# A change to a kernel

A Trainium2 kernel in Tile for eight cores. Each change is traced through the code before it is run; then its result is given, and at the end why.

## The inputs

From the reference program:

~~~python
kernel_name = 'mk_perceiver_d1_seqx_r2_6fbb17'
~~~

The reference program's inputs, by name, type and shape, before any split over the cores:

~~~text
x: bfloat16 [4, 128, 512]
ctx_1024: bfloat16 [4, 2048, 512]
L0_xattn_w_proj: bfloat16 [512, 512]
L0_xattn_b_proj: bfloat16 [512]
L0_attn_norm_w: bfloat16 [512]
L0_attn_W_in: bfloat16 [512, 192]
L0_attn_b_in: bfloat16 [192]
L0_attn_W_x: bfloat16 [64, 64]
L0_attn_b_x: bfloat16 [64]
L0_attn_W_dt: bfloat16 [64, 64]
L0_attn_b_dt: bfloat16 [64]
L0_attn_W_out: bfloat16 [64, 512]
L0_attn_b_out: bfloat16 [512]
L0_ffn_gate_w: bfloat16 [8, 512]
L0_ffn_gate_bias: bfloat16 [8]
L0_ffn_w1: bfloat16 [8, 512, 512]
L0_ffn_w3: bfloat16 [8, 512, 512]
L0_ffn_w2: bfloat16 [8, 512, 512]
L0_ffn_sw1: bfloat16 [1024, 512]
L0_ffn_sw3: bfloat16 [1024, 512]
L0_ffn_sw2: bfloat16 [512, 1024]
~~~

## The kernel

This version passes the check below.

~~~python
import concourse.bass as bass
from concourse import mybir
from concourse.masks import make_identity
from concourse.replica_groups import get_cc_xor_peer_info
BF, F32 = mybir.dt.bfloat16, mybir.dt.float32
AF = mybir.ActivationFunctionType
ALU = mybir.AluOpType
G8 = [list(range(8))]
CB = ("core_a", "core_b")
C8 = ("core_a", "core_b", "hbm")
def input_shard_spec():
    return {
        "x": (CB, None, None),
        "ctx_1024": (CB, None, "hbm"),
        "L0_ffn_w1": (C8, None, None),
        "L0_ffn_w3": (C8, None, None),
        "L0_ffn_w2": (C8, None, None),
        "L0_ffn_sw1": ("hbm", None),
        "L0_ffn_sw3": ("hbm", None),
        "L0_ffn_sw2": (None, "hbm"),
    }
def kernel(tc, ins, outs):
    nc = tc.nc
    x, ctx = ins["x"], ins["ctx_1024"]
    pid = nc.partition_id()
    half = pid % 2
    SC = float(32.0 ** -0.5)
    ET = mybir.EngineType
    with tc.sbuf_pool(name="w", bufs=1) as wp, tc.psum_pool(name="psM", bufs=1) as psM, \
            tc.manual_schedule(engines={ET.PE, ET.Activation, ET.DVE, ET.SP}):
        def T(shape, dt, name):
            return wp.tile(shape, dt, name=name)
        xt = T([128, 512], BF, "xt")
        nc.sync.dma_start(out=xt[:], in_=x[0, :, :])
        wxd = T([128, 128], BF, "wxd")
        nc.vector.memset(wxd[:], 0.0)
        nc.scalar.dma_start(out=wxd[0:64, 0:64], in_=ins["L0_attn_W_x"][:, :])
        nc.scalar.dma_start(out=wxd[64:128, 64:128], in_=ins["L0_attn_W_dt"][:, :])
        nw = T([128, 4], BF, "nw")
        nc.scalar.dma_start(out=nw[:], in_=ins["L0_attn_norm_w"][:].rearrange("(c p) -> p c", p=128))
        wg = T([128, 4, 64], BF, "wg")
        nc.scalar.dma_start(out=wg[:], in_=ins["L0_attn_W_in"][:, 128:192].rearrange("(c p) f -> p c f", p=128))
        kT = T([128, 2, 2048], BF, "kT")
        nc.sync.dma_start_transpose(out=kT[:, :, 0:512], in_=ctx[0, 0:512, :])
        ident = T([128, 128], BF, "ident")
        make_identity(nc, ident[:])
        vn = T([128, 16, 256], BF, "vn")
        def vload(p):
            nc.sync.dma_start(out=vn[:, 4 * p:4 * p + 4, :],
                                in_=ctx[0, p * 512:(p + 1) * 512, :].rearrange("(c p) d -> p c d", p=128))
        vload(0)
        winT = T([128, 1, 512], BF, "winT")
        for a, b in ((512, 1024), (1024, 2048)):
            nc.sync.dma_start_transpose(out=kT[:, :, a:b], in_=ctx[0, a:b, :])
            if a == 512:
                nc.sync.dma_start_transpose(out=winT[:], in_=ins["L0_attn_W_in"][:, 0:128])
            vload(a // 512)
        vload(3)
        wpn = T([128, 4, 512], BF, "wpn")
        nc.sync.dma_start(out=wpn[:], in_=ins["L0_xattn_w_proj"][:, :].rearrange("(c p) e -> p c e", p=128))
        wpT = T([128, 4, 512], BF, "wpT")
        wT = {}
        for n in ("sw1", "sw3", "w1", "w3"):
            wT[n] = T([128, 4, 512], BF, n + "T")
            src = ins["L0_ffn_" + n]
            src = src[0, :, :] if n[0] == "w" else src[:, :]
            nc.sync.dma_start_transpose(out=wT[n][:], in_=src)
        wN = {}
        def w2load(n):
            wT[n] = T([128, 4, 512], BF, n + "T")
            wN[n] = T([128, 4, 512], BF, n + "N")
            src = ins["L0_ffn_" + n]
            src = src[0, :, :] if n[0] == "w" else src[:, :]
            if n == "w2":
                nc.vector.memset(wN[n][0:1, 0, 0:1], 0.0)
            nc.sync.dma_start(out=wN[n][:], in_=src.rearrange("(c p) i -> p c i", p=128))
        w2load("sw2")
        wz = T([128, 256], BF, "wz")
        nc.vector.memset(wz[:], 0.0)
        def warm(n, pool, tag):
            wu = pool.tile([128, 256], F32, name="wu", tag=tag)
            for _ in range(n):
                nc.tensor.matmul(wu[:], lhsT=wz[:, 0:128], rhs=wz[:], start=True, stop=True)
        warm(19, psM, "b0")
        qbd = T([128, 2, 4, 128], BF, "qbd")
        nc.vector.memset(qbd[:], 0.0)
        va = T([128, 16, 8, 33], BF, "va")
        nc.vector.memset(va[:, :, :, 32:33], 1.0)
        mh = T([128, 2], F32, "mh")
        nc.vector.memset(mh[:], -0.5)
        pz2 = T([128, 2, 128], BF, "pz2")
        nc.vector.memset(pz2[:], 0.0)
        perm = T([128, 128], BF, "perm")
        identF = T([128, 128], F32, "identF")
        nc.vector.tensor_copy(perm[:, 0:64], ident[:, bass.ds(half * 64, 64)])
        nc.vector.tensor_copy(perm[:, 64:128], ident[:, bass.ds((pid + 1) % 2 * 64, 64)])
        nc.vector.tensor_copy(pz2[:, 0, 0:64], perm[:, 0:64])
        nc.vector.tensor_copy(pz2[:, 1, 64:128], perm[:, 0:64])
        nc.vector.tensor_copy(identF[:], ident[:])
        bhl = T([128, 2, 192], BF, "bhl")
        st = T([128, 6], F32, "st")
        mv = T([128, 2], F32, "mv")
        nc.vector.bn_stats(st[:], xt[:])
        nc.vector.bn_aggr(mv[:], st[:])
        ve = T([128, 1], F32, "ve")
        nc.vector.tensor_scalar(ve[:], mv[:, 1:2], 1e-5, None, ALU.add)
        rs = T([128, 1], F32, "rs")
        nc.gpsimd.tensor_tensor(rs[:], ve[:], mh[:, 0:1], ALU.pow)
        xq = T([128, 256], BF, "xq")
        nc.vector.tensor_scalar(xq[:], xt[:, bass.ds(half * 256, 256)], mv[:, 0:1], rs[:], ALU.subtract, ALU.mult)
        for g in range(2):
            tq = psM.tile([128, 128], BF, name="tq", tag="b%d" % (1 + g))
            nc.tensor.transpose(tq[:], xq[:, g * 128:(g + 1) * 128], ident[:])
            for h in range(4):
                eng = nc.vector.tensor_copy if h % 2 else nc.scalar.copy
                eng(qbd[32 * h:32 * h + 32, g, h, :], tq[32 * h:32 * h + 32, :])
        tx = psM.tile([128, 4, 128], BF, name="tx", tag="b3")
        for c in range(4):
            nc.tensor.transpose(tx[:, c, :], xt[:, c * 128:(c + 1) * 128], ident[:])
        nc.vector.memset(bhl[:], 0.0)
        epsP = T([128, 2], F32, "epsP")
        nc.vector.memset(epsP[:, 0:1], 1e-5)
        nc.vector.memset(epsP[:, 1:2], 1e-13)
        beta = T([128, 1], F32, "beta")
        nc.vector.memset(beta[:], float((1e-5 / 512) ** 0.5))
        bprow = T([128, 512], BF, "bprow")
        nc.vector.memset(bprow[:], 0.0)
        e0 = T([128, 128], BF, "e0")
        nc.vector.memset(e0[:], 0.0)
        nc.vector.memset(e0[0:1, :], 1.0)
        on5 = T([128, 128], BF, "on5")
        nc.vector.memset(on5[:], 1.0 / 512)
        wfc = T([128, 4, 193], BF, "wfc")
        nc.vector.memset(wfc[:, :, 192:193], 1.0 / 512)
        one = T([1, 128], BF, "one")
        nc.vector.memset(one[:], 1.0)
        yT = T([65, 128], BF, "yT")
        nc.vector.memset(yT[64:65, :], 1.0)
        wos = T([65, 2], F32, "wos")
        nc.vector.memset(wos[0:64, 1:2], 0.25)
        nc.vector.memset(wos[64:65, 1:2], 1.0)
        ec = T([128, 8], F32, "ec")
        nc.vector.memset(ec[:], 2.718281828459045)
        bcol = T([128, 4], BF, "bcol")
        nc.gpsimd.dma_start(out=bcol[:], in_=ins["L0_xattn_b_proj"][:].rearrange("(c p) -> p c", p=128))
        gq = nc.gpsimd
        gq.dma_start(out=bprow[0:1, :], in_=ins["L0_xattn_b_proj"][:].rearrange("(o d) -> o d", o=1))
        binu = T([128, 1], BF, "binu")
        gq.dma_start(out=binu[:], in_=ins["L0_attn_b_in"][0:128].rearrange("(p c) -> p c", c=1))
        brw = T([1, 192], BF, "brw")
        gq.dma_start(out=brw[:, 0:64], in_=ins["L0_attn_b_x"][:].rearrange("(o d) -> o d", o=1))
        gq.dma_start(out=brw[:, 64:128], in_=ins["L0_attn_b_dt"][:].rearrange("(o d) -> o d", o=1))
        gq.dma_start(out=brw[:, 128:192], in_=ins["L0_attn_b_in"][128:192].rearrange("(o d) -> o d", o=1))
        wor = T([65, 512], BF, "wor")
        gq.dma_start(out=wor[0:64, :], in_=ins["L0_attn_W_out"][:, :])
        gq.dma_start(out=wor[64:65, :], in_=ins["L0_attn_b_out"][:].rearrange("(o d) -> o d", o=1))
        gwn = T([8, 512], BF, "gwn")
        gq.dma_start(out=gwn[:], in_=ins["L0_ffn_gate_w"][:, :])
        gbb = T([128, 8], BF, "gbb")
        last = gq.dma_start(out=gbb[:], in_=ins["L0_ffn_gate_bias"][:].partition_broadcast(128))
        nc.gpsimd.remote_dma_hostgen_rebase()
        def score(sc, c, g, stop=True):
            nc.tensor.matmul(sc[:, g * 512:(g + 1) * 512], lhsT=kT[:, g, bass.ds(c * 128, 128)],
                             rhs=qbd[:, g, :, :].rearrange("p h t -> p (h t)"), start=True, stop=stop)
        On = T([128, 8, 32], BF, "On")
        rec = T([128, 8, 1], F32, "rec")
        def normalise(O, j):
            hs_ = slice(4 * j, 4 * j + 4)
            nc.vector.tensor_tensor(On[:, hs_, :], O[:, hs_, 0:32], rec[:, hs_, :].to_broadcast([128, 4, 32]), ALU.mult)
        AX = mybir.AxisListType.X
        side = {c: [] for c in range(17)}
        def at(c):
            return lambda f: side[c].append(f)
        mxs = T([128, 2], BF, "mxs")
        flag = T([1, 1], mybir.dt.int32, "flag")
        xT = T([128, 4, 128], BF, "xT")
        def vcopy(p):
            nc.vector.tensor_copy(va[:, 4 * p:4 * p + 4, :, 0:32],
                                  vn[:, 4 * p:4 * p + 4, :].rearrange("p c (h d) -> p c h d", h=8))
        sq = {}
        def squares(p, eng):
            sq[p] = T([128, 2048], BF, "sq%d" % p)
            vv = vn[:, 8 * p:8 * p + 8, :].rearrange("p c d -> p (c d)")
            eng.tensor_tensor(sq[p][:], vv, vv, ALU.mult)
        def halve(a, b, w):
            nc.vector.tensor_tensor(a[:, 0:w], a[:, 0:w], b, ALU.max)
        def vfold(p):
            for w in (1024, 512):
                halve(sq[p], sq[p][:, w:2 * w], w)
        def vjoin():
            halve(sq[1], sq[0][:, 0:512], 512)
            for w in (256, 128):
                halve(sq[1], sq[1][:, w:2 * w], w)
            nc.vector.reduce_max(mxs[:, 0:1], sq[1][:, 0:128], axis=AX)
        wf = T([128, 4, 192], BF, "wf")
        M = T([128, 4, 193], BF, "M")
        psum = {}
        def mblock(kk):
            pm = psM.tile([128, 2, 193], F32, name="pm", tag="b%d" % (2 + kk))
            for k in (2 * kk, 2 * kk + 1):
                for c in range(4):
                    nc.tensor.matmul(pm[:, k % 2, :], lhsT=wpn[:, c, k * 128:(k + 1) * 128], rhs=wfc[:, c, :],
                                     start=(c == 0), stop=(c == 3))
            nc.vector.tensor_copy(M[:, 2 * kk:2 * kk + 2, :], pm[:])
        @at(0)
        def _():
            vcopy(0)
            vcopy(1)
            squares(0, nc.vector)
            squares(1, nc.gpsimd)
            vfold(0)
        @at(2)
        def _():
            pu = psM.tile([128, 4, 128], F32, name="pu", tag="b2")
            for c in range(4):
                nc.tensor.matmul(pu[:, c, :], lhsT=winT[:, 0, c * 128:(c + 1) * 128], rhs=wxd[:], start=True, stop=True)
            nw2 = T([128, 4], F32, "nw2")
            nc.vector.tensor_scalar(nw2[:], nw[:], 0.5, None, ALU.mult)
            nc.vector.tensor_tensor(wf[:, :, 0:64], pu[:, :, 0:64], nw[:].unsqueeze(2).to_broadcast([128, 4, 64]), ALU.mult)
            nc.vector.tensor_tensor(wf[:, :, 64:128], pu[:, :, 64:128], nw2[:].unsqueeze(2).to_broadcast([128, 4, 64]), ALU.mult)
            nc.vector.tensor_tensor(wf[:, :, 128:192], wg[:], nw2[:].unsqueeze(2).to_broadcast([128, 4, 64]), ALU.mult)
            vcopy(2)
        @at(5)
        def _():
            cm = psM.tile([128, 192], F32, name="cm", tag="b1")
            for c in range(4):
                nc.tensor.matmul(cm[:], lhsT=on5[:], rhs=wf[:, c, :], start=(c == 0), stop=(c == 3))
            nc.vector.tensor_tensor(wfc[:, :, 0:192], wf[:], cm[:].unsqueeze(1).to_broadcast([128, 4, 192]), ALU.subtract)
            nc.vector.tensor_tensor(xT[:], tx[:], bcol[:].unsqueeze(2).to_broadcast([128, 4, 128]), ALU.add)
            vcopy(3)
        @at(5)
        def _():
            qs = T([128, 256], BF, "qs")
            nc.vector.tensor_tensor(qs[:], xq[:], xq[:], ALU.mult)
            qn = T([128, 8], F32, "qn")
            nc.vector.tensor_reduce(qn[:], qs[:].rearrange("p (g d) -> p g d", d=32), AX, ALU.add)
            nc.vector.reduce_max(mxs[:, 1:2], qn[:], axis=AX)
        pms = {}
        for u in range(8):
            @at(7 + u)
            def _(u=u):
                kk, k = u // 4, u // 2
                if u % 4 == 0:
                    pms[kk] = psM.tile([128, 2, 193], F32, name="pm", tag="b%d" % (2 + kk))
                for c in (2 * (u % 2), 2 * (u % 2) + 1):
                    nc.tensor.matmul(pms[kk][:, k % 2, :], lhsT=wpn[:, c, k * 128:(k + 1) * 128], rhs=wfc[:, c, :],
                                     start=(c == 0), stop=(c == 3), skip_group_check=True)
                if u % 4 == 3:
                    nc.vector.tensor_copy(M[:, 2 * kk:2 * kk + 2, :], pms[kk][:])
        brow = T([1, 192], F32, "brow")
        gwT = T([128, 4, 8], BF, "gwT")
        @at(8)
        def _():
            bro = psM.tile([128, 128], F32, name="bro", tag="b1")
            nc.tensor.matmul(bro[:], lhsT=binu[:].to_broadcast([128, 128]), rhs=wxd[:], start=True, stop=True)
            nc.vector.tensor_tensor(brow[:, 0:128], bro[0:1, :], brw[:, 0:128], ALU.add)
            nc.gpsimd.tensor_copy(brow[:, 128:192], brw[:, 128:192])
            nc.gpsimd.tensor_scalar(brow[:, 64:192], brow[:, 64:192], 0.5, None, ALU.mult)
            nc.gpsimd.tensor_copy(bhl[0:1, 0, :], brow[:])
            nc.gpsimd.tensor_tensor(bhl[0:1, 1, :], brow[:], bhl[0:1, 0, :], ALU.subtract)
        @at(6)
        def _():
            vfold(1)
            vjoin()
        @at(12)
        def _():
            pg = psM.tile([128, 2, 128], F32, name="pg", tag="b1")
            for j in range(2):
                nc.tensor.matmul(pg[:, j, :], lhsT=mxs[:, j:j + 1].to_broadcast([128, 128]), rhs=ident[:], start=True, stop=True)
            g2 = T([1, 2], F32, "g2")
            nc.vector.reduce_max(g2[:], pg[0:1, :, :], axis=AX)
            gp = T([1, 1], F32, "gp")
            nc.vector.tensor_tensor(gp[:], g2[:, 0:1], g2[:, 1:2], ALU.mult)
            nc.vector.tensor_scalar(flag[:], gp[:], float(70.0 ** 2), None, ALU.is_le)
        woc = T([65, 513], BF, "woc")
        with tc.psum_pool(name="psS", bufs=2) as psS:
            O = psM.tile([128, 8, 33], F32, name="O", tag="b0")
            sc, P = {}, {}
            def front(c):
                if c == 0:
                    sc[c] = [psM.tile([128, 512], F32, name="sc0", tag="b%d" % (1 + g)) for g in range(2)]
                    for g in range(2):
                        nc.tensor.matmul(sc[c][g][:], lhsT=kT[:, g, 0:128], rhs=qbd[:, g, :, :].rearrange("p h t -> p (h t)"), start=True, stop=True)
                    return
                sc[c] = psS.tile([128, 1024], F32, name="sc")
                for g in range(2):
                    score(sc[c], c, g)
            front(0)
            front(1)
            front(2)
            for c in range(16):
                P[c] = wp.tile([128, 1024], BF, name="P", bufs=3)
                if c == 0:
                    for g in range(2):
                        nc.scalar.activation(P[c][:, g * 512:(g + 1) * 512], sc[c][g][:], AF.Exp, scale=SC)
                else:
                    nc.scalar.activation(P[c][:], sc[c][:], AF.Exp, scale=SC)
                if c == 0:
                    for f in side[0]:
                        f()
                if 0 < c < 14:
                    front(c + 2)
                if c == 15:
                    ppre = psM.tile([128, 193], F32, name="ppre", tag="b2")
                    for k in range(4):
                        nc.tensor.matmul(ppre[:], lhsT=xT[:, k, :], rhs=wfc[:, k, :], start=(k == 0), stop=False, skip_group_check=True)
                for h in range(8):
                    nc.tensor.matmul(O[:, h, :], lhsT=P[c][:, h * 128:(h + 1) * 128], rhs=va[:, c, h, :],
                                     start=(c == 0 and h == 0), stop=(c == 15), skip_group_check=True)
                if c > 0:
                    for f in side[c]:
                        f()
            loads, (safe,) = nc.values_load_multi_w_load_instructions(flag[:], min_val=0, max_val=1)
            last = [l for l in loads if (l.ins if hasattr(l, "ins") else l).engine == ET.Pool][0]
            tc.hold_ready_signals(G8, behind=last.ins if hasattr(last, "ins") else last)
            with tc.If(safe == 0, preferred_fallthrough_block=False):
                mxp = T([128, 4, 8], F32, "mxp")
                with tc.For_i(0, 4) as kc:
                    for h in range(8):
                        sn = psS.tile([128, 512], F32, name="sn", tag="sc")
                        nc.tensor.matmul(sn[:], lhsT=qbd[:, h // 4, h % 4, :], rhs=kT[:, h // 4, bass.ds(kc * 512, 512)], start=True, stop=True)
                        nc.vector.reduce_max(mxp[:, bass.ds(kc, 1), h:h + 1], sn[:], axis=AX)
                mxb = T([128, 8], BF, "mxb")
                nc.vector.reduce_max(mxb[:], mxp[:].rearrange("p k h -> p h k"), axis=AX)
                tm = psM.tile([8, 128], BF, name="tm", tag="b3")
                nc.tensor.transpose(tm[:], mxb[:], ident[:])
                tms = T([8, 128], BF, "tms")
                nc.vector.tensor_copy(tms[:], tm[:])
                mxr = T([8, 8, 128], BF, "mxr")
                nc.vector.tensor_tensor(mxr[:], tms[:].unsqueeze(1).to_broadcast([8, 8, 128]),
                                        ident[0:8, 0:8].unsqueeze(2).to_broadcast([8, 8, 128]), ALU.mult)
                neg = T([8, 128], BF, "neg")
                nc.vector.memset(neg[:], -1.0)
                zz = T([8, 128], BF, "zz")
                nc.vector.memset(zz[:], 0.0)
                nc.tensor.matmul(O[:].rearrange("p h d -> p (h d)"), lhsT=zz[:], rhs=va[0:8, 0, :, :].rearrange("p h d -> p (h d)"),
                                 start=True, stop=False, skip_group_check=True)
                with tc.For_i(0, 16) as c:
                    s2 = psS.tile([128, 1024], F32, name="s2", tag="sc")
                    for g in range(2):
                        score(s2, c, g, stop=False)
                        nc.tensor.matmul(s2[:, g * 512:(g + 1) * 512], lhsT=neg[:],
                                         rhs=mxr[:, 4 * g:4 * g + 4, :].rearrange("p h t -> p (h t)"), start=False, stop=True)
                    P2 = wp.tile([128, 1024], BF, name="P2")
                    nc.scalar.activation(P2[:], s2[:], AF.Exp, scale=SC)
                    for h in range(8):
                        nc.tensor.matmul(O[:, h, :], lhsT=P2[:, h * 128:(h + 1) * 128],
                                         rhs=va[:, bass.ds(c, 1), h, :].rearrange("p o d -> p (o d)"),
                                         start=False, stop=False, skip_group_check=True)
        def bcast(dst, src, **kw):
            with tc.collective(replica_groups=G8, shared_outs=[dst], sems=1) as cc:
                (r,) = cc.sems
                n = cc.remote_dma_broadcast_einops(dst, src, remote_sem=r, **kw)
                cc.wait_inc(r, n, acquire=[dst])
        with tc.psum_pool(name="psF", bufs=2) as psF:
            wcnt = [0]
            def w2tr(n, i):
                pw = psF.tile([128, 4, 128], BF, name="pwt", tag="ab"[wcnt[0] % 2])
                wcnt[0] += 1
                for c in range(4):
                    nc.tensor.transpose(pw[:, c, :], (wN[n] if n in wN else wpn)[:, c, i * 128:(i + 1) * 128], ident[:])
                return pw
            def w2block(n, i, eng):
                pw = w2tr(n, i)
                eng((wT[n] if n in wT else wpT)[:, i, :], pw[:].rearrange("p a b -> p (a b)"))
            early = w2tr("wp", 0)
            nc.vector.reciprocal(rec[:], O[:, :, 32:33])
            for j in range(2):
                normalise(O, j)
            oT = T([128, 2, 128], BF, "oT")
            for j in range(2):
                tO = psM.tile([128, 128], BF, name="tO", tag=("b3", "b1")[j])
                nc.tensor.transpose(tO[:], On[:, 4 * j:4 * j + 4, :].rearrange("p h d -> p (h d)"), ident[:])
                nc.vector.tensor_copy(oT[:, j, :], tO[:])
            evP = [T([128, 8, 128], BF, "evP%d" % j) for j in range(2)]
            with tc.collective(replica_groups=G8, shared_outs=[e[:] for e in evP], sems=2) as cc:
                for j in range(2):
                    n = cc.remote_dma_broadcast_einops(evP[j][:], oT[:, j, :], remote_sem=cc.sems[j], repeat="R p f -> S p R f")
                for j in range(2):
                    cc.wait_inc(cc.sems[j], n, acquire=[evP[j][:]])
            dum = T([1, 8], BF, "dum")
            nc.scalar.activation(dum[:], one[:, 0:8], AF.Silu)
            def proj(src, side_, last):
                for j in range(2):
                    for d, w, fs in ((x1c, wpT, slice(0, 512)), (ppre, M, slice(0, 193))):
                        nc.tensor.matmul(d[:], lhsT=src(j),
                                         rhs=w[:, bass.ds(side_ * 2 + j, 1), fs].rearrange("p o f -> p (o f)"),
                                         start=False, stop=(last and j == 1), skip_group_check=True)
            nc.scalar.copy(wpT[:, 0, :], early[:].rearrange("p a b -> p (a b)"))
            for i in range(1, 4):
                w2block("wp", i, nc.vector.tensor_copy if i % 2 else nc.scalar.copy)
            x1c = psM.tile([128, 512], F32, name="x1c", tag="b1")
            nc.tensor.matmul(x1c[:], lhsT=ident[:], rhs=xt[:], start=True, stop=False, skip_group_check=True)
            nc.tensor.matmul(x1c[:], lhsT=e0[:], rhs=bprow[:], start=False, stop=False, skip_group_check=True)
            w2load("w2")
            nc.vector.reduce_sum(wos[:, 0:1], wor[:], axis=AX)
            nc.vector.tensor_scalar(wos[:, 0:1], wos[:, 0:1], 1.0 / 512, None, ALU.mult)
            nc.vector.tensor_scalar(woc[:, 0:512], wor[:], wos[:, 0:1], wos[:, 1:2], ALU.subtract, ALU.mult)
            nc.vector.tensor_scalar(woc[:, 512:513], wos[:, 0:1], wos[:, 1:2], None, ALU.mult)
            proj(lambda j: oT[:, j, :], half, False)
            RS = float(512.0 ** -0.5)
            proj(lambda j: evP[j][:, bass.ds((pid // 2) * 2 + (pid + 1) % 2, 1), :].rearrange("p o d -> p (o d)"), (pid + 1) % 2, True)
            pT = psM.tile([64, 3, 128], F32, name="pT", tag="b3")
            for s in range(3):
                for j in range(2):
                    nc.tensor.matmul(pT[:, s, :], lhsT=bhl[:, j, s * 64:(s + 1) * 64], rhs=e0[:], start=(s == 0 and j == 0), stop=False,
                                     skip_group_check=True)
            junk = T([128, 512], BF, "junk")
            v1 = T([128, 1], F32, "v1")
            nc.scalar.activation(junk[:], x1c[:], AF.Square, scale=RS, accum_out=v1[:])
            mo = T([128, 1], F32, "mo")
            nc.vector.tensor_copy(mo[:], ppre[:, 192:193])
            mm = T([128, 1], F32, "mm")
            nc.vector.tensor_tensor(mm[:], mo[:], mo[:], ALU.mult)
            r1 = T([128, 2], F32, "r1")
            ve1 = T([128, 2], F32, "ve1")
            nc.vector.tensor_scalar(ve1[:], epsP[:], mm[:], v1[:], ALU.subtract, ALU.add)
            x1f = T([128, 512], F32, "x1f")
            nc.vector.tensor_scalar(x1f[:], x1c[:], mo[:], None, ALU.subtract)
            for j in (1, 0):
                nc.gpsimd.tensor_tensor(r1[:, j:j + 1], ve1[:, j:j + 1], mh[:, 0:1], ALU.pow)
            pps = T([128, 192], BF, "pps")
            nc.scalar.copy(pps[:], ppre[:, 0:192])
            late = [w2tr("sw2", i) for i in range(4)]
            dr1 = T([128, 128], BF, "dr1")
            nc.vector.tensor_scalar(dr1[:], ident[:], r1[:, 1:2], None, ALU.mult)
            drA = T([128, 128], F32, "drA")
            nc.vector.scalar_tensor_tensor(drA[:], identF[:], r1[:, 0:1], identF[:], ALU.mult, ALU.add)
            for s in range(3):
                nc.tensor.matmul(pT[:, s, :], lhsT=pps[:, s * 64:(s + 1) * 64], rhs=dr1[:], start=False, stop=True,
                                 skip_group_check=True)
            Tt = T([64, 3, 128], F32, "Tt")
            nc.scalar.activation(Tt[:, 0:2, :], pT[:, 0:2, :], AF.Tanh)
            nc.scalar.activation(Tt[:, 2, :], pT[:, 2, :], AF.Tanh)
            def put(n, i, pw, eng):
                eng(wT[n][:, i, :], pw[:].rearrange("p a b -> p (a b)"))
            for i in (0, 1):
                put("sw2", i, late[i], nc.scalar.copy)
            x2c = psM.tile([128, 512], F32, name="x2c", tag="b0")
            nc.tensor.matmul(x2c[:], lhsT=drA[:], rhs=x1f[:], start=True, stop=False)
            aa = T([64, 128], F32, "aa")
            nc.gpsimd.tensor_scalar(aa[:], Tt[:, 1, :], -0.5, 0.5, ALU.mult, ALU.add)
            b2 = T([64, 128], F32, "b2")
            nc.vector.scalar_tensor_tensor(b2[:], Tt[:, 1, :], 1.0, Tt[:, 0, :], ALU.add, ALU.mult)
            h2 = T([64, 128], F32, "h2")
            nc.vector.tensor_tensor_scan(h2[:], aa[:], b2[:], 0.0, ALU.mult, ALU.add)
            nc.vector.scalar_tensor_tensor(yT[0:64, :], Tt[:, 2, :], 1.0, h2[:], ALU.add, ALU.mult)
            for i in (2, 3):
                put("sw2", i, late[i], nc.vector.tensor_copy)
            nc.tensor.matmul(x2c[:], lhsT=yT[:], rhs=woc[:, 0:512], start=False, stop=True)
            pmo = psM.tile([128, 1], F32, name="pmo", tag="b2")
            nc.tensor.matmul(pmo[:], lhsT=yT[:], rhs=woc[:, 512:513], start=True, stop=True)
            v2 = T([128, 1], F32, "v2")
            nc.scalar.activation(junk[:], x2c[:], AF.Square, bias=beta[:], scale=RS, accum_out=v2[:])
            x2cb = T([128, 512], BF, "x2cb")
            nc.vector.tensor_copy(x2cb[:], x2c[:])
            r2 = T([128, 1], F32, "r2")
            nc.gpsimd.tensor_tensor(r2[:], v2[:], mh[:, 0:1], ALU.pow)
            later = [w2tr("w2", i) for i in range(4)]
            warm(5, psM, "b1")
            put("w2", 0, later[0], nc.scalar.copy)
            put("w2", 1, later[1], nc.scalar.copy)
            mo2 = T([128, 1], F32, "mo2")
            nc.vector.tensor_tensor(mo2[:], pmo[:], mo[:], ALU.add)
            dr2 = T([128, 128], BF, "dr2")
            nc.vector.tensor_scalar(dr2[:], perm[:], r2[:], None, ALU.mult)
            x3 = T([128, 2, 4, 64], BF, "x3")
            for j, (tag, eng) in enumerate((("b1", nc.vector.tensor_copy), ("b3", nc.scalar.copy))):
                t3 = psM.tile([128, 4, 64], F32, name="t3", tag=tag)
                for c in range(4):
                    nc.tensor.matmul(t3[:, c, :], lhsT=x2cb[:, c * 128:(c + 1) * 128], rhs=dr2[:, 64 * j:64 * j + 64], start=True, stop=True)
                eng(x3[:, j, :, :], t3[:])
            warm(1, psM, "b2")
            pgw = psM.tile([128, 4, 8], BF, name="pgw", tag="b2")
            for c in range(4):
                nc.tensor.transpose(pgw[:, c, :], gwn[:, c * 128:(c + 1) * 128], ident[0:8, 0:8])
            nc.scalar.copy(gwT[:], pgw[:])
            put("w2", 2, later[2], nc.scalar.copy)
            put("w2", 3, later[3], nc.vector.tensor_copy)
            x2b = T([128, 512], BF, "x2b")
            nc.scalar.activation(x2b[:], x2c[:], AF.Identity, bias=mo2[:])
            x2l = T([128, 512], BF, "x2l")
            nc.vector.tensor_tensor(x2l[:], x2c[:], x2cb[:], ALU.subtract)
            ev3 = T([128, 8, 256], BF, "ev3")
            bcast(ev3[:], x3[:, 0, :, :].rearrange("p c t -> p (c t)"), repeat="R p f -> S p R f")
            s1 = psF.tile([128, 4, 128], F32, name="s1", tag="a")
            s3 = psF.tile([128, 4, 128], F32, name="s3", tag="b")
            for ps, n in ((s1, "sw1"), (s3, "sw3")):
                for i in range(4):
                    for c in range(4):
                        nc.tensor.matmul(ps[:, i, :], lhsT=wT[n][:, c, i * 128:(i + 1) * 128], rhs=x3[:, :, c, :],
                                         start=(c == 0), stop=(c == 3))
            ss = T([128, 4, 128], BF, "ss")
            nc.scalar.activation(ss[:], s1[:], AF.Silu)
            hs = T([128, 4, 128], BF, "hs")
            nc.vector.tensor_tensor(hs[:], s3[:], ss[:], ALU.mult)
            def router_a():
                pd = T([128, 128], BF, "pd")
                for j in range(2):
                    nc.gpsimd.tensor_copy(pd[:, 64 * j:64 * j + 64], perm[:, 0:64])
                r2h = T([128, 2], BF, "r2h")
                nc.gpsimd.tensor_copy(r2h[:, 0:1], r2[:])
                nc.gpsimd.tensor_tensor(r2h[:, 1:2], r2[:], r2h[:, 0:1], ALU.subtract)
                xr = []
                for src, tag, eng in ((x2cb, "b1", nc.scalar.copy), (x2l, "b3", nc.vector.tensor_copy)):
                    rl = psM.tile([128, 4, 128], F32, name="rl", tag=tag)
                    for c in range(4):
                        nc.tensor.matmul(rl[:, c, :], lhsT=src[:, c * 128:(c + 1) * 128], rhs=pd[:], start=True, stop=True)
                    xx = T([128, 4, 128], BF, "xr" + tag)
                    xr.append((rl, xx, eng))
                return xr, pd, r2h
            def router_copy(xr):
                for rl, xx, eng in xr:
                    eng(xx[:], rl[:])
            def router_b(xr, pd, r2h):
                pl = psM.tile([128, 10], F32, name="pl", tag="b2")
                for c in range(4):
                    for q in range(2):
                        nc.tensor.matmul(pl[:, 0:8], lhsT=xr[q][1][:, c, :], rhs=gwT[:, c, :], start=(c == 0 and q == 0), stop=(c == 3 and q == 1))
                nc.tensor.matmul(pl[:, 8:10], lhsT=pd[:], rhs=r2h[:], start=True, stop=True, skip_group_check=True)
                mx = T([128, 2], F32, "mx")
                nc.vector.reduce_max(mx[:, 0:1], pl[:, 0:8], axis=AX)
                nc.vector.reduce_sum(mx[:, 1:2], pl[:, 8:10], axis=AX)
                lg = T([128, 8], F32, "lg")
                nc.vector.tensor_scalar(lg[:], pl[:, 0:8], mx[:, 0:1], mx[:, 1:2], ALU.subtract, ALU.mult)
                eg = T([128, 8], F32, "eg")
                nc.gpsimd.tensor_tensor(eg[:], ec[:], lg[:], ALU.pow)
                return eg
            def router_c(eg):
                sg = T([128, 1], F32, "sg")
                nc.vector.reduce_sum(sg[:], eg[:], axis=AX)
                rg = T([128, 1], F32, "rg")
                nc.vector.reciprocal(rg[:], sg[:])
                sco = T([128, 8], F32, "sco")
                nc.vector.tensor_scalar(sco[:], eg[:], rg[:], None, ALU.mult)
                sb = T([128, 8], F32, "sb")
                nc.vector.tensor_tensor(sb[:], sco[:], gbb[:], ALU.add)
                top = T([128, 8], F32, "top")
                nc.vector.max(top[:], sb[:])
                gt = T([128, 8], F32, "gt")
                nc.vector.scalar_tensor_tensor(gt[:], sb[:], top[:, 1:2], sco[:], ALU.is_ge, ALU.mult)
                return gt
            def router_d(gt):
                for r in range(8):
                    if r < 4:
                        nc.scalar.activation(dg[:, r, :], ident[:], AF.Copy, scale=gt[:, r:r + 1])
                    else:
                        nc.gpsimd.tensor_scalar(dg[:, r, :], ident[:], gt[:, r:r + 1], None, ALU.mult)
            dg = T([128, 8, 128], BF, "dg")
            ra = router_a()
            hT = T([128, 4, 512], BF, "hT")
            e3 = ev3[:].rearrange("p r (c t) -> p r c t", c=4)
            for i in range(4):
                h1 = psF.tile([128, 512], F32, name="h1", tag="a")
                h3 = psF.tile([128, 512], F32, name="h3", tag="b")
                for ps, n in ((h1, "w1"), (h3, "w3")):
                    for c in range(4):
                        nc.tensor.matmul(ps[:], lhsT=wT[n][:, c, i * 128:(i + 1) * 128], rhs=e3[:, :, c, :],
                                         start=(c == 0), stop=(c == 3))
                sl = wp.tile([128, 512], BF, name="sl", bufs=2)
                nc.scalar.activation(sl[:], h1[:], AF.Silu)
                nc.vector.tensor_tensor(hT[:, i, :], h3[:], sl[:], ALU.mult)
                if i == 3:
                    router_d(gt)
                if i == 0:
                    router_copy(ra[0])
                if i == 1:
                    eg = router_b(*ra)
                    pz = psM.tile([128, 512], F32, name="pz", tag="b1")
                    for q in range(4):
                        nc.tensor.matmul(pz[:], lhsT=hs[:, q, :], rhs=wT["sw2"][:, q, :], start=(q == 0), stop=(q == 3))
                    zo = T([128, 256], BF, "zo")
                    zp = T([128, 256], BF, "zp")
                    for z, o, eng in ((zp, 64, nc.vector.tensor_copy), (zo, 0, nc.scalar.copy)):
                        eng(z[0:64, :], pz[o:o + 64, 0:256])
                        eng(z[64:128, :], pz[o:o + 64, 256:512])
                    evZ = T([128, 8, 256], BF, "evZ")
                    bcast(evZ[:], zp[:], repeat="R p f -> S p R f")
                if i == 2:
                    gt = router_c(eg)
            pf = []
            CW = (160, 96)
            CS = (slice(0, 160), slice(160, 256))
            for j in range(2):
                pf.append(psM.tile([128, CW[j]], F32, name="pf%d" % j, tag=("b0", "b3")[j]))
                cs = CS[j]
                for e in range(2):
                    nc.tensor.matmul(pf[j][:], lhsT=pz2[:, e, :], rhs=x2b[:, 256 * e + cs.start:256 * e + cs.stop], start=(e == 0), stop=False)
                nc.tensor.matmul(pf[j][:], lhsT=ident[:], rhs=zo[:, cs], start=False, stop=False)
                nc.tensor.matmul(pf[j][:], lhsT=ident[:],
                                 rhs=evZ[:, bass.ds((pid // 2) * 2 + (pid + 1) % 2, 1), cs].rearrange("p o d -> p (o d)"),
                                 start=False, stop=False)
            yr = [T([128, 8, CW[j]], BF, "yr%d" % j) for j in range(2)]
            ysb = [T([128, 8, CW[j]], BF, "ysb%d" % j) for j in range(2)]
            ob = [T([128, CW[j]], BF, "ob%d" % j) for j in range(2)]
            evF = T([128, 8, 256], BF, "evF")
            with tc.collective(replica_groups=G8, shared_outs=[y[:] for y in yr] + [evF[:]], sems=4) as cc:
                held = []
                def l2mm(py, i, lh, w, e):
                    nc.tensor.matmul(py[:], lhsT=lh[i], rhs=w[i][:, e, :], start=(i == 0), stop=(i == 3))
                for j in range(2):
                    for k in range(4):
                        w = [wT["w2"][:, i, :].rearrange("p (e f) -> p e f", e=2)[:, :, CS[j]] for i in range(4)]
                        lh = [hT[:, i, k * 128:(k + 1) * 128] for i in range(4)]
                        for e in range(2):
                            tag = ("b1", "a", "a", "b")[k] if e else ("b2", "b", "b2", "b")[k]
                            py = (psM if tag[1:] else psF).tile([128, CW[j]], F32, name="py", tag=tag)
                            todo = [(py, i, lh, w, e) for i in range(4)]
                            held.append((todo[3], k, e, py))
                            for t in todo[:3]:
                                l2mm(*t)
                            if j == k == e == 0:
                                continue
                            for t, kk, ee, pp in held:
                                l2mm(*t)
                                eng = nc.scalar.copy if ee else nc.vector.tensor_copy
                                for t in range(2):
                                    eng(ysb[j][64 * ee:64 * ee + 64, 2 * kk + t, :], pp[64 * t:64 * t + 64, :])
                            held = []
                    n = cc.remote_dma_broadcast_einops(yr[j][:], ysb[j][:], remote_sem=cc.sems[j], rearrange="R p S f -> S p R f")
                for j in range(2):
                    cc.wait_inc(cc.sems[j], n, acquire=[yr[j][:]])
                    for k in range(8):
                        nc.tensor.matmul(pf[j][:], lhsT=dg[:, k, :], rhs=yr[j][:, k, :], start=False, stop=(k == 7))
                    nc.vector.tensor_copy(ob[j][:], pf[j][:])
                    m = cc.remote_dma_broadcast_einops(evF[:, :, CS[j]], ob[j][:], remote_sem=cc.sems[2 + j], repeat="R p f -> S p R f")
                for j in range(2):
                    cc.wait_inc(cc.sems[2 + j], m, acquire=[evF[:]])
            ov = outs[0][:, :, :].rearrange("b (h t) (e d) -> e t (b h) d", h=2, e=2)
            for e, eng in enumerate((nc.sync, nc.scalar)):
                eng.dma_start(out=ov[e], in_=evF[64 * e:64 * e + 64, :, :])
~~~

## The check

Each version is built for the chip and then run in the instruction-level simulator with its race detector on. The run must end, and the outputs must be finite and agree with the reference within bounds. A version can fail by a data race, a semaphore race, a deadlock, NaN or inf, wrong values, a read of memory that it has not written, or a refusal by the build. The simulator fills memory that was never written with NaN and refuses most reads of bytes that still belong to an earlier tile. Tile gives a tile its slot at its first write; tiles of one tag take their slots in the order in which the code first writes them, while other ready work may be reordered; a deadlock over slots is found when the kernel is built. The race detector takes semaphore waits and drains, with what follows from them, as order. Queue order serves between TensorE's matmuls and transposes, except in the row-tile case below; on another engine it does not order a compute instruction's write after an earlier compute instruction's read, whatever the distance. It also counts as data races, when nothing orders them, two engines on one PSUM bank and 32-partition quadrant, reads included; two matmuls from different row tiles of one tiling mode into one bank and quadrant; and two Pool instructions in which different Q7 cores both read or both write the same 16 partitions, the cores being counted from each operand's start partition. A wait on an engine's compute instruction covers its earlier compute instructions. Most reads of SBUF or PSUM bytes last written under another tensor's name are refused, padding included.

## Change 1, to the kernel above

~~~diff
--- before.py
+++ after.py
@@ -245,8 +245,8 @@
                 for c in (2 * (u % 2), 2 * (u % 2) + 1):
                     nc.tensor.matmul(pms[kk][:, k % 2, :], lhsT=wpn[:, c, k * 128:(k + 1) * 128], rhs=wfc[:, c, :],
                                      start=(c == 0), stop=(c == 3), skip_group_check=True)
-                if u % 4 == 3:
-                    nc.vector.tensor_copy(M[:, 2 * kk:2 * kk + 2, :], pms[kk][:])
+                if u == 3:
+                    nc.vector.tensor_copy(M[:, 0:2, :], pms[0][:])
         brow = T([1, 192], F32, "brow")
         gwT = T([128, 4, 8], BF, "gwT")
         @at(8)
@@ -285,6 +285,10 @@
                 sc[c] = psS.tile([128, 1024], F32, name="sc")
                 for g in range(2):
                     score(sc[c], c, g)
+            def values(c):
+                for h in range(8):
+                    nc.tensor.matmul(O[:, h, :], lhsT=P[c][:, h * 128:(h + 1) * 128], rhs=va[:, c, h, :],
+                                     start=(c == 0 and h == 0), stop=(c == 15), skip_group_check=True)
             front(0)
             front(1)
             front(2)
@@ -304,9 +308,8 @@
                     ppre = psM.tile([128, 193], F32, name="ppre", tag="b2")
                     for k in range(4):
                         nc.tensor.matmul(ppre[:], lhsT=xT[:, k, :], rhs=wfc[:, k, :], start=(k == 0), stop=False, skip_group_check=True)
-                for h in range(8):
-                    nc.tensor.matmul(O[:, h, :], lhsT=P[c][:, h * 128:(h + 1) * 128], rhs=va[:, c, h, :],
-                                     start=(c == 0 and h == 0), stop=(c == 15), skip_group_check=True)
+                if c < 15:
+                    values(c)
                 if c > 0:
                     for f in side[c]:
                         f()
@@ -322,7 +325,7 @@
                         nc.vector.reduce_max(mxp[:, bass.ds(kc, 1), h:h + 1], sn[:], axis=AX)
                 mxb = T([128, 8], BF, "mxb")
                 nc.vector.reduce_max(mxb[:], mxp[:].rearrange("p k h -> p h k"), axis=AX)
-                tm = psM.tile([8, 128], BF, name="tm", tag="b3")
+                tm = psM.tile([8, 128], BF, name="tm", tag="b1")
                 nc.tensor.transpose(tm[:], mxb[:], ident[:])
                 tms = T([8, 128], BF, "tms")
                 nc.vector.tensor_copy(tms[:], tm[:])
@@ -335,25 +338,29 @@
                 nc.vector.memset(zz[:], 0.0)
                 nc.tensor.matmul(O[:].rearrange("p h d -> p (h d)"), lhsT=zz[:], rhs=va[0:8, 0, :, :].rearrange("p h d -> p (h d)"),
                                  start=True, stop=False, skip_group_check=True)
-                with tc.For_i(0, 16) as c:
+                def safe_exp(c, P2):
                     s2 = psS.tile([128, 1024], F32, name="s2", tag="sc")
                     for g in range(2):
                         score(s2, c, g, stop=False)
                         nc.tensor.matmul(s2[:, g * 512:(g + 1) * 512], lhsT=neg[:],
                                          rhs=mxr[:, 4 * g:4 * g + 4, :].rearrange("p h t -> p (h t)"), start=False, stop=True)
+                    nc.scalar.activation(P2[:], s2[:], AF.Exp, scale=SC)
+                with tc.For_i(0, 15) as c:
                     P2 = wp.tile([128, 1024], BF, name="P2")
-                    nc.scalar.activation(P2[:], s2[:], AF.Exp, scale=SC)
+                    safe_exp(c, P2)
                     for h in range(8):
                         nc.tensor.matmul(O[:, h, :], lhsT=P2[:, h * 128:(h + 1) * 128],
                                          rhs=va[:, bass.ds(c, 1), h, :].rearrange("p o d -> p (o d)"),
                                          start=False, stop=False, skip_group_check=True)
+                safe_exp(15, P[15])
+            values(15)
         def bcast(dst, src, **kw):
             with tc.collective(replica_groups=G8, shared_outs=[dst], sems=1) as cc:
                 (r,) = cc.sems
                 n = cc.remote_dma_broadcast_einops(dst, src, remote_sem=r, **kw)
                 cc.wait_inc(r, n, acquire=[dst])
         with tc.psum_pool(name="psF", bufs=2) as psF:
-            wcnt = [0]
+            wcnt = [1]
             def w2tr(n, i):
                 pw = psF.tile([128, 4, 128], BF, name="pwt", tag="ab"[wcnt[0] % 2])
                 wcnt[0] += 1
@@ -364,14 +371,16 @@
                 pw = w2tr(n, i)
                 eng((wT[n] if n in wT else wpT)[:, i, :], pw[:].rearrange("p a b -> p (a b)"))
             early = w2tr("wp", 0)
+            wcnt[0] = 1
             nc.vector.reciprocal(rec[:], O[:, :, 32:33])
             for j in range(2):
                 normalise(O, j)
             oT = T([128, 2, 128], BF, "oT")
             for j in range(2):
-                tO = psM.tile([128, 128], BF, name="tO", tag=("b3", "b1")[j])
+                tO = psF.tile([128, 128], BF, name="tO", tag="a")
                 nc.tensor.transpose(tO[:], On[:, 4 * j:4 * j + 4, :].rearrange("p h d -> p (h d)"), ident[:])
                 nc.vector.tensor_copy(oT[:, j, :], tO[:])
+            nc.vector.tensor_copy(M[:, 2:4, :], pms[1][:])
             evP = [T([128, 8, 128], BF, "evP%d" % j) for j in range(2)]
             with tc.collective(replica_groups=G8, shared_outs=[e[:] for e in evP], sems=2) as cc:
                 for j in range(2):
~~~

### Trace

1. The diff, hunk by hunk.
 - Side block `at(7+u)`: the copy at u==7 (`pms[1]`, tag b3, to `M[:, 2:4]`) leaves; the one at u==3 stays as `M[:, 0:2]` from `pms[0]`, tag b2.
 - New `values(c)`: eight matmuls into O (b0), reading `P[c]` and `va`.
 - Main loop: calls `values(c)` for c below 15.
 - If block: `tm` goes from b3 to b1.
 - If block: new `safe_exp(c, P2)`; loop 0..14; then `safe_exp(15, P[15])`. After the If comes `values(15)`.
 - `wcnt` starts at 1, and is reset to 1 after `early`.
 - `tO` goes from psM b3/b1 to psF tag a.
 - The `M[:, 2:4]` copy now follows the oT copies.

2. Copies into M. For u=0..3, kk=0 and k=0,0,1,1; for u=4..7, kk=1 and k=2,2,3,3. The old expression gave `M[:, 0:2]` at u=3 and `M[:, 2:4]` at u=7 from `pms[1]`. The new lines give the same slices from the same tiles. `pms[1]` is set at u=4, c=11, so the late name exists. Does anything read M[:, 2:4] before the late copy? The c==15 block multiplies `xT` by `wfc`, not M. The only readers are the two `proj` calls, which come after `nc.vector.tensor_copy(M[:, 2:4, :], pms[1][:])` in the code. Tile records that write and makes the PE wait on DVE. All four M blocks are written.

3. Do the contents of `pms[1]` survive until then? k=3's `start` clears bits of the whole bank after k=2's group is complete; the Trainium skill's PSUM page says bits are cleared, not data, so k=2's sums stay. The tile must also keep bank b3. Tenants of b3 in code order: `tx` (last read at c=5), `pms[1]` (c=11..), formerly `tm`, formerly `tO` j=0, then `pT`. Both intermediate users have moved off. `pT` is first written after both `proj` calls, hence after the copy. Had `tm` stayed on b3, the If would have waited on a release that comes later; the change to b1 removes that.

4. b1's tenants: `tq` (g=0), `sc0` g=0, `cm`, `bro`, `pg` (c=12), `tm`, then `x1c`. `pg` is last read by `nc.vector.reduce_max(g2[:], pg[0:1, :, :], axis=AX)`, before the If on DVE; `tm` is read by `tms` inside the If; `x1c` is written after. No tenant waits on a later one. b2 goes from `pms[0]` (copied at c=10) to `ppre` (c=15), unchanged.

5. `values(c)`. c=0: `start` true on h=0 only, clearing O's bank; h=1..7 find clear bits and overwrite. c=7: accumulates. c=14: accumulates, then `side[14]` runs u=7. c=15: P[15] is made by the Exp; no values; `side[15]` is empty. On the ordinary path the If is skipped and `values(15)` adds the last chunk with stop=True. Sixteen chunks reach O, once each, and `nc.vector.reciprocal(rec[:], O[:, :, 32:33])` comes after.

6. The safe path. `zz` zeroes O by a start=True matmul over 264 columns, discarding chunks 0..14; the loop adds c=0..14 with maxima subtracted; `safe_exp(15, P[15])` overwrites P[15]; `values(15)` adds it. Again 16 chunks, all on the safe scale. Could chunk 15's unsafe part leak into O? P[15] is rewritten whole, [128,1024], from s2's full 1024 columns. With an int c, `bass.ds(c * 128, 128)` is ds(1920,128), within 2048. `score(..., stop=False)` followed by the `neg` matmul is the same sequence as before, on a 2-bank s2.

7. Is P[15] still its own tile across the If? Tag P has three slots; P[15] is the last of sixteen, so none follows it. P[12], whose slot it takes, is read by `values(12)`. P[15] is not released until `values(15)` has read it. The rewrite in the If is a write after write on Activation, with no earlier reader of P[15]; Tile tracks both, and the PE read after the If depends on either writer. P2 has its own tag with one slot, written after s2 within each trip, as before.

8. psS tag sc inside the If: `sn`, looped `s2`, then one more `s2`. Each is read by its reduce_max or Exp and released; two slots suffice. `values(15)` is indented inside psS but only touches O, in psM.

9. psF tags. a and b hold two slots of one bank each, the four banks psS gave up. wcnt 1: `early` takes b (slot 1 of 2). It becomes 2 and is reset to 1. `tO` j=0 and j=1 take both a slots. `w2block` i=1: b, second slot; i=2: a, after tO j=0 is copied to oT; i=3: b, after `early` is read. That reader, `nc.scalar.copy(wpT[:, 0, :], early[:]...)`, stands before the block loop and waits only on `early`. wcnt then is 4, as in the old count 0+1+3. `late` 0..3 go a,b,a,b, as before, with all earlier tenants copied out by then. No slot cycle.

10. Collisions: DVE copying tO j=0 reads one bank while PE writes tO j=1 in another. The late M copy reads b3, which PE next writes at `pT`. PE reusing psF banks after Exp reads sc[15]: `values(15)` already needed that Exp's output, and Tile orders the bank reuse besides.

11. Engine order, since PE, ACT and DVE are manually scheduled. PE: `values(15)`, early, tO0, tO1, three transposes, x1c, proj. DVE: rec, two normalise, two oT copies, M copy, then `wpT` i=1 and i=3. The tO transposes need On, which needs O; DVE's copies need tO; i=3's transpose needs ACT's `early` copy. ACT's `dum` and `early` copies need nothing from later PE work. No cycle.

12. Operand rules: `tO` is a BF transpose of BF input into PSUM, copied by DVE to SBUF, legal; `pms[1]` is F32 PSUM to BF SBUF on DVE, legal. No SBUF tile is added, and no GpSimd instruction changes.

13. Weighing. No fault was found. The riskiest new access is the late read of P[15] after a branch that may rewrite it; the last-in-tag slot and `safe_exp(15, P[15])` close it. Next is the long hold of `pms[1]` in b3, closed by moving `tm` and `tO` off that tag. The forecast is a pass.

Verdict before the run: it passes the check (chance of passing: 88 in 100).

### Result

The version passed the check.

## Why change 1 passed

A near version deadlocked:

~~~text
concourse.bass_interp.DeadlockException: Deadlock detected!
Tile tm_604 (needed by I-564, BassTileConditionalBlock from kernel.py::319) is waiting for a slot of tag 'b3' of pool 'psM' (bufs=1); all of that tag's slots are held by pm_488.
If the tiles on a line above must be live at the same time, raise bufs= for their tag or give some of them another tag.
Core 0, ins I-648, InstMatmult from kernel.py::290 deadlocked waiting for instruction I-647, InstActivation from kernel.py::347 to complete in instruction I-648
Core 0, ins I-648, InstMatmult from kernel.py::290 deadlocked waiting for instruction I-639, InstMatmult from kernel.py::352 to start in instruction I-648
[cut]
~~~

From that version to this one:

~~~diff
--- before.py
+++ after.py
@@ -326,5 +326,5 @@
                 mxb = T([128, 8], BF, "mxb")
                 nc.vector.reduce_max(mxb[:], mxp[:].rearrange("p k h -> p h k"), axis=AX)
-                tm = psM.tile([8, 128], BF, name="tm", tag="b3")
+                tm = psM.tile([8, 128], BF, name="tm", tag="b1")
                 nc.tensor.transpose(tm[:], mxb[:], ident[:])
                 tms = T([8, 128], BF, "tms")
~~~

The weak place is bank tag b3 of `psM`. Moving the `M[:, 2:4, :]` copy behind the oT copies keeps `pms[1]` (the `pm` tile of that tag) alive past the `tc.If` block, because `nc.vector.tensor_copy(M[:, 2:4, :], pms[1][:])` is its last reader. Any b3 tile first written in between must wait for a release that comes only later.

In the near version `tm` was such a tile. Its message says so: tile `tm_604`, needed by the conditional block, waits for a slot of tag 'b3' with bufs=1, and all slots are held by `pm_488`. The block cannot start until the copy has run. The copy cannot come first: it stands behind the oT copies on DVE, which need O after `values(15)`, which stands behind the block. The two versions differ only in the tag of `tm`.

With `tag="b1"` the earlier tenant is `pg`, whose reader `nc.vector.reduce_max(g2[:], pg[0:1, :, :], axis=AX)` stands at chunk 12, before the block. `tO`, the other former b3 user, is in `psF` tag a, and `pT` is first written after both `proj` calls, so after the copy.

The rule, one slot per tag of `psM` (bufs=1) until its tile is released, comes from the message.

On a chip. No chip run of this version is shown, and a pass in the simulator leaves that open.

The trace in hindsight. The forecast was right. Step 3 decided it: with `tm` left on b3, "the If would have waited on a release that comes later", which is what the near version's message reports; step 4 closes the new tag b1. Step 9's count holds: the reset 1 plus 3 blocks gives 4, and so did the old 0, plus 1 for `early`, plus 3. Step 11 is loose in "three transposes": they are three `w2block` calls of four transposes each, which changes nothing in the order it argues. The pass settles, for the simulator, the doubts over the slots of `P[15]` and of `psF`. Whether this run took the safe branch is not shown, so the rewrite of `P[15]` there and the values of that path remain a matter of the code.

To carry over. When a PSUM tile's last read is moved past a conditional block, list every tile of the same single-slot tag first written between the old read and the new one, inside the block too, and raise `bufs=` for their tag or give each of them another tag, one whose earlier tenant is last read before that tile's first write, and before the block if that tile is first written inside it.
